# A change to a kernel

A Trainium2 kernel in Tile. Each change is traced through the code before it is run; then its result is given, and at the end why.

## The inputs

From the reference program:

~~~python
kernel_name = 'mk_prb_d1_jaxref_r4_77c99b'
_drawn_inputs = setup_inputs
def setup_inputs(seed: int=0):
    np.random.seed(seed)
    _w = jnp.asarray
    def _L0_attn_setup():
        import jax, jax.numpy as jnp
        import numpy as np
        B, N, D = (2, 512, 256)
        H, WS = (16, 128)
        DH = D // H
        HALF = WS // 2
        key = jax.random.key(seed)
        ks = jax.random.split(key, 5)
        return {'x': jax.random.normal(ks[0], (B, N, D), dtype=jnp.float32), 'Wqkv': jax.random.normal(ks[1], (D, 3 * D), dtype=jnp.float32) * 0.02, 'bqkv': jax.random.normal(ks[2], (3 * D,), dtype=jnp.float32) * 0.02, 'Wout': jax.random.normal(ks[3], (D, D), dtype=jnp.float32) * 0.02, 'bout': jax.random.normal(ks[4], (D,), dtype=jnp.float32) * 0.02}
    _L0_attn_in = _L0_attn_setup()
    def _L0_ffn_setup():
        import jax, jax.numpy as jnp
        import numpy as np
        NEG_INF = -1e+30
        def _moe_forward(x, router_w, router_b, w1, b1, w2, b2, top_k=2):
            B, S, D = x.shape
            E = router_w.shape[1]
            logits = jnp.einsum('bsd,de->bse', x, router_w) + router_b
            top_vals, top_idx = jax.lax.top_k(logits, top_k)
            keep = jax.nn.one_hot(top_idx, E, dtype=logits.dtype).sum(-2) > 0
            sparse_logits = jnp.where(keep, logits, NEG_INF)
            gating = jax.nn.softmax(sparse_logits, axis=-1)
            xf = x.reshape(-1, D)
            gf = gating.reshape(-1, E)
            h = jax.nn.relu(jnp.einsum('td,edh->eth', xf, w1) + b1[:, None, :])
            y = jnp.einsum('eth,ehd->etd', h, w2) + b2[:, None, :]
            out = jnp.einsum('etd,te->td', y, gf)
            return out.reshape(B, S, D)
        key = jax.random.key(seed)
        ks = jax.random.split(key, 5)
        B, S, D, E, H = (2, 512, 256, 8, 1024)
        scale = 0.02
        return {'x': jax.random.normal(ks[0], (B, S, D), dtype=jnp.float32), 'router_w': jax.random.normal(ks[1], (D, E), dtype=jnp.float32) * scale, 'router_b': jnp.zeros((E,), dtype=jnp.float32), 'w1': jax.random.normal(ks[2], (E, D, H), dtype=jnp.float32) * scale, 'b1': jnp.zeros((E, H), dtype=jnp.float32), 'w2': jax.random.normal(ks[3], (E, H, D), dtype=jnp.float32) * scale, 'b2': jnp.zeros((E, D), dtype=jnp.float32)}
    _L0_ffn_in = _L0_ffn_setup()
    _d = {'L0_attn_x': _L0_attn_in['x'], 'L0_attn_Wqkv': _L0_attn_in['Wqkv'], 'L0_attn_bqkv': _L0_attn_in['bqkv'], 'L0_attn_Wout': _L0_attn_in['Wout'], 'L0_attn_bout': _L0_attn_in['bout'], 'L0_ffn_router_w': _L0_ffn_in['router_w'], 'L0_ffn_router_b': _L0_ffn_in['router_b'], 'L0_ffn_w1': _L0_ffn_in['w1'], 'L0_ffn_b1': _L0_ffn_in['b1'], 'L0_ffn_w2': _L0_ffn_in['w2'], 'L0_ffn_b2': _L0_ffn_in['b2']}
    _x0 = _d['L0_attn_x']
    _d['L0_attn_x'] = jax.random.normal(jax.random.fold_in(jax.random.key(seed), 1), (8, 512, 256), dtype=_x0.dtype)
    del _x0
    return _d
def setup_inputs(seed=0):
    import zlib
    import numpy as np
    out = dict(_drawn_inputs(seed))
    spreads = {'L0_ffn_router_b': (0.0, 0.303), 'L0_ffn_b1': (0.0, 0.537), 'L0_ffn_b2': (0.0, 0.1)}
    factors = {'L0_attn_Wqkv': 6.085, 'L0_attn_bqkv': 7.665, 'L0_attn_Wout': 5.009, 'L0_attn_bout': 2.933}
    for name, (base, spread) in spreads.items():
        noise = np.random.default_rng([zlib.crc32(name.encode()), seed]).standard_normal(out[name].shape)
        drawn = base * np.exp(spread * noise) if base else spread * noise
        out[name] = jnp.asarray(drawn.astype(out[name].dtype))
    for name, factor in factors.items():
        out[name] = (out[name] * factor).astype(out[name].dtype)
    return out
~~~

## The kernel

This version passes the check below. Parts that the changes do not touch are left out, as marked.

~~~python
from contextlib import ExitStack, nullcontext
import concourse.bass as bass
import concourse.tile as tile
from concourse import mybir
from concourse.ap import dram_disjoint_views
from concourse.bass import ts
from concourse.masks import make_identity
from concourse._compat import with_exitstack
F32 = mybir.dt.float32
BF16 = mybir.dt.bfloat16
I32 = mybir.dt.int32
AF = mybir.ActivationFunctionType
ALU = mybir.AluOpType
AX = mybir.AxisListType
PSUM = bass.MemoryType.PSUM
DRAM = bass.MemoryType.DRAM
ORDER = mybir.DependencyInfo(mybir.DependencyClass.NoSync, mybir.DependencyReason.DATA)
@with_exitstack
def kernel_body(
    ctx: ExitStack,
# ... lines 21 to 32 left out
    out: bass.AP,
):
    nc = tc.nc
    B, N, D = x.shape
    E, _, HID = w1.shape
    P = 128
    NH, DH, HALF = 16, 16, 64
    KC = D // P
# ... lines 41 to 46 stand in the diff
    TILES = (TOPK * B * N + E * (TS - 1)) // TS
    SURE = TILES - 2
    THIRD = 44
    LN_EPS = 1e-5
    QSCALE = DH ** -0.5
    NEG = -1e30
    const = ctx.enter_context(tc.tile_pool(name="const", bufs=1))
    rows = ctx.enter_context(tc.tile_pool(name="rows", bufs=1))
    wpool = ctx.enter_context(tc.tile_pool(name="wpool", bufs=2))
    spool = ctx.enter_context(tc.tile_pool(name="spool", bufs=3))
# ... lines 57 to 64 stand in the diff
    dram = ctx.enter_context(tc.tile_pool(name="dram", bufs=1, space=DRAM))
    dr = ctx.enter_context(tc.tile_pool(name="dr", bufs=2, space=DRAM))
    ps_c = ctx.enter_context(tc.tile_pool(name="ps_c", bufs=2, space=PSUM))
    ps_t = ctx.enter_context(tc.tile_pool(name="ps_t", bufs=1, space=PSUM))
    ps_a = ctx.enter_context(tc.tile_pool(name="ps_a", bufs=1, space=PSUM))
    ps_m = ctx.enter_context(tc.tile_pool(name="ps_m", bufs=3, space=PSUM))
    pe_last = []
    def pe(op):
        if pe_last:
            tc.add_manual_dep(op.ins, pe_last.pop(), ORDER, reason="order of PE")
        pe_last.append(op.ins.name)
        return op
    def matmul(*args, **kwargs):
        return pe(nc.tensor.matmul(*args, **kwargs))
    def transpose(*args):
        return pe(nc.tensor.transpose(*args))
    xd = dram.tile([B * N, D], F32, tag="xd", name="xd")
    gd = dram.tile([1 + NA * TOPK * P, 1], F32, tag="gd", name="gd")
    b1d = dram.tile([E, P, HC], F32, tag="b1d", name="b1d")
    ctx.enter_context(
# ... lines 85 to 92 left out
    for b in range(B):
        if b % 2 == 0:
            pair = wpool.tile(
                [P, 2, NT, D], F32, tag=("w1", "w2")[b // 2 % 2], name=f"x_{b}"
            )
        xt[b] = pair[:, b % 2]
        nc.sync.dma_start(out=xt[b], in_=x[b].rearrange("(t p) d -> p t d", p=P))
    braw = const.tile([6, A, 32], F32, tag="braw", name="braw")
    for s in range(3):
        nc.scalar.dma_start(
            out=braw[2 * s : 2 * s + 2],
            in_=bqkv[s * D : (s + 1) * D].rearrange("(a i r) -> i a r", i=2, r=32),
        )
    rw = const.tile([P, KC, 32], F32, tag="rw", name="rw")
    nc.gpsimd.memset(rw.rearrange("p k e -> p (k e)"), 0.0)
    nc.scalar.dma_start(out=rw[:, :, 0:E], in_=router_w.rearrange("(k p) e -> p k e", p=P))
# ... lines 109 to 115 stand in the diff
    wo = const.tile([P, 2, D], F32, tag="wo", name="wo")
    bo = const.tile([P, D], F32, tag="bo", name="bo")
    def load_others():
        nc.sync.dma_start(out=b1raw, in_=b1.rearrange("e (c p) -> (e c) p", p=P))
        nc.sync.dma_start(
            out=wv, in_=wqkv[:, 2 * D : 3 * D].rearrange("(k p) m -> p k m", p=P)
        )
        for a in range(A):
            nc.sync.dma_start(
                out=wo[32 * a : 32 * a + 32],
                in_=wout[64 * a : 64 * a + 64].rearrange("(i r) m -> r i m", r=32),
            )
        nc.sync.dma_start(out=bo, in_=bout.partition_broadcast(P))
# ... lines 129 to 131 left out
    ident = const.tile([P, P], F32, tag="ident", name="ident")
    make_identity(nc, ident)
    col_i = const.tile([P, P], I32, tag="col_i", name="col_i")
    nc.gpsimd.iota(col_i, pattern=[[1, P]], base=0, channel_multiplier=0)
    cols = const.tile([P, P, 16], BF16, tag="cols", name="cols")
    one = const.tile([1, 1], F32, tag="one", name="one")
    nc.vector.memset(one, 1.0)
    nc.scalar.activation(one, one, AF.Sqrt)
    nc.scalar.copy(cols, col_i.unsqueeze(2).to_broadcast([P, P, 16]))
    num_i = const.tile([P, 2], I32, tag="num_i", name="num_i")
    nc.gpsimd.iota(num_i, pattern=[[P, 2]], base=0, channel_multiplier=1)
    place_i = const.tile([P, 1], I32, tag="place_i", name="place_i")
    nc.gpsimd.iota(place_i, pattern=[[0, 1]], base=0, channel_multiplier=1)
    desc = const.tile([P, E], F32, tag="desc", name="desc")
    for e in range(E):
        nc.gpsimd.memset(desc[:, e : e + 1], float(E - e))
    for k in range(KC):
        for s in range(2):
            nc.gpsimd.tensor_copy(
                wqk[:, k, s],
                raw[:, k, ts(s, D)].rearrange("p (a i r) -> p i a r", i=2, r=32),
# ... lines 153 to 155 left out
    after = const.tile([P, P], BF16, tag="after", name="after")
    nc.gpsimd.memset(after, -1.0)
    nc.gpsimd.affine_select(
        out=after, in_=after, pattern=[[-1, P]], compare_op=ALU.is_ge, fill=0.0,
        base=0, channel_multiplier=1,
    )
    goon = const.tile([P, E, NA], BF16, tag="goon", name="goon")
    nc.gpsimd.memset(goon.rearrange("p e n -> p (e n)"), 1.0)
# ... lines 164 to 228 stand in the diff
            nc.scalar.copy(wide_b[:, i, :], bqk[:, 2, i : i + 1].to_broadcast([P, P]))
        yield
        pm = ps_m.tile([P, 512], F32, tag="m", name="bo_")
        for i in range(2):
            matmul(pm[:, 0:D], wide_b[:, i, :], wo[:, i, :], start=(i == 0), stop=(i == 1))
        nc.vector.tensor_add(bo, bo, pm[:, 0:D])
        yield
    b1T = const.tile([P, E * HC], F32, tag="b1T", name="b1T")
    def turn_b1():
        pm = ps_m.tile([P, 512], F32, tag="m", name="b1ps")
        transpose(pm[:, 0 : E * HC], b1raw, ident[: E * HC, : E * HC])
        nc.scalar.copy(b1T, pm[:, 0 : E * HC])
# ... lines 241 to 246 left out
    hn = const.tile([P, NA * TOPK, 2], BF16, tag="hn", name="hn")
    colb = const.tile([P, (TILES + 1) // 2 * 2], BF16, tag="colb", name="colb")
    def columns():
# ... lines 250 to 252 left out
        for i in range(2):
            nc.vector.tensor_scalar(hn[:, :, i], col[:, 0 : NA * TOPK], 1.0, None, ALU.add)
        nc.vector.tensor_copy(colb, col_i[:, 0 : (TILES + 1) // 2 * 2])
    mv = const.tile([P, NA, 3], F32, tag="mv", name="mv")
    rstd = const.tile([P, NA], F32, tag="rstd", name="rstd")
    shift = const.tile([P, NA], F32, tag="shift", name="shift")
    lg = const.tile([P, NA, E], F32, tag="lg", name="lg")
    xnT, xns, turned, early = {}, {}, {}, {}
    def stats(b: int):
        for h in range(2):
            n = b * NT + 2 * h
# ... lines 264 to 267 left out
    def variances(lo: int, hi: int):
        c = slice(lo * NT, hi * NT)
        var = wk.tile([P, (hi - lo) * NT], F32, tag="var", name=f"var_{lo}")
        tmp = wk.tile([P, (hi - lo) * NT], F32, tag="tmp", name=f"tmp_{lo}")
        nc.vector.tensor_scalar(var, mv[:, c, 2], 1.0 / D, LN_EPS, ALU.mult, ALU.add)
        early[lo] = var, tmp
    def root(lo: int):
        var, tmp = early[lo]
        nc.scalar.activation(tmp, var, AF.Sqrt)
    def inverse(lo: int, hi: int):
        c = slice(lo * NT, hi * NT)
        var, tmp = early.pop(lo)
        r = rstd[:, c]
        nc.vector.reciprocal(r, tmp)
        nc.vector.tensor_mul(tmp, r, r)
        nc.vector.scalar_tensor_tensor(tmp, tmp, -0.5, var, ALU.mult, ALU.mult)
        nc.vector.scalar_tensor_tensor(r, tmp, 1.5, r, ALU.add, ALU.mult)
        nc.vector.scalar_tensor_tensor(shift[:, c], mv[:, c, 1], -1.0, r, ALU.mult, ALU.mult)
    def norm(u: int, by_dve: bool):
        b, h = u // 2, u % 2
        if h == 0:
            xns[b] = io.tile([P, NT, D], F32, tag="xn", name=f"xn_{b}")
            xnT[b] = rows.tile([P, KC, N], F32, tag=f"r{b}", name=f"xnT_{b}")
        for t in (2 * h, 2 * h + 1):
            i = b * NT + t
            if by_dve and t % 2 == 1:
                nc.vector.tensor_scalar(
                    xns[b][:, t, :], xt[b][:, t, :], rstd[:, i : i + 1], shift[:, i : i + 1],
                    ALU.mult, ALU.add,
                )
            else:
                nc.scalar.activation(
                    xns[b][:, t, :], xt[b][:, t, :], AF.Identity, bias=shift[:, i : i + 1],
                    scale=rstd[:, i : i + 1],
                )
        if h == 1:
            nc.sync.dma_start(
                out=xd[b * N : (b + 1) * N].rearrange("(t p) d -> p t d", p=P), in_=xns[b]
            )
        if u % 3 < 2:
            pm = ps_c.tile([P, 2, KC, P], F32, tag="c", name=f"xt_{u}")
        else:
            pm = ps_a.tile([P, 2, KC, P], F32, tag="av", name=f"xt_{u}")
        for n in range(2):
            for k in range(KC):
                transpose(pm[:, n, k, :], xns[b][:, 2 * h + n, ts(k, P)], ident)
        turned[u] = pm
    def keep(u: int, by_act: bool):
        b, h = u // 2, u % 2
        to = xnT[b][:, :, ts(h, 2 * P)].rearrange("p k (n q) -> p k n q", n=2)
        of = turned.pop(u).rearrange("p n k q -> p k n q")
        if by_act:
            nc.scalar.copy(to, of)
        else:
            nc.vector.tensor_copy(to, of)
    wide = {}
    early_tile = o_pool.tile([P, 2, N], F32, tag="o", name="early")
    scratch = early_tile.rearrange("p j q -> p (j q)")
    def logits(b: int):
        pm = ps_m.tile([P, 512], F32, tag="m", name=f"lg_{b}")
        for k in range(KC):
            for t in range(NT):
                matmul(
                    pm[32 * t : 32 * t + 32, 0:P], rw[:, k, :], xnT[b][:, k, ts(t, P)],
                    start=(k == 0), stop=(k == KC - 1), skip_group_check=True,
                )
        wide[b] = pm
    def keep_logits(b: int):
        pm = wide[b]
        wide[b] = scratch[:, ts(b % 2, P)]
        nc.scalar.copy(wide[b], pm[:, 0:P])
    def turn_logits(b: int):
        pm = ps_m.tile([P, 512], F32, tag="m", name=f"lt_{b}")
        transpose(pm[:, 0:P], wide.pop(b), ident)
        wide[b] = pm
    def add_bias(b: int):
        pm = wide.pop(b)
        nc.vector.tensor_add(
            lg[:, b * NT : (b + 1) * NT, :],
            pm[:, 0:P].rearrange("p (t e) -> p t e", e=32)[:, :, 0:E],
            rb.unsqueeze(1).to_broadcast([P, NT, E]),
        )
    tok = const.tile([P, TILES], I32, tag="tok", name="tok")
    dest = const.tile([P, TILES], I32, tag="dest", name="dest")
    gate = const.tile([P, TILES], I32, tag="gate", name="gate")
    eid = const.tile([P, TILES], I32, tag="eid", name="eid")
    filled = const.tile([P, 1], I32, tag="filled", name="filled")
# ... lines 355 to 362 stand in the diff
        n = (hi - lo) * NT
        full = [P, n, E]
        def over(t):
            return t.unsqueeze(2).to_broadcast(full)
        pr = wk.tile([P, n], F32, tag="small", name=f"small_{lo}")
        pri, l2 = (
            scratch[:, (2 + m) * P : (2 + m) * P + n * E].rearrange("p (n e) -> p n e", e=E)
            for m in range(2)
        )
        for k, src in enumerate((lg[:, c], l2)):
# ... lines 373 to 375 left out
            nc.vector.tensor_tensor(pri, src, over(mx), ALU.is_equal)
            yield
            nc.vector.tensor_mul(pri, pri, desc.unsqueeze(1).to_broadcast(full))
# ... lines 379 to 381 left out
            nc.vector.tensor_tensor(sel[:, k, c], pri, over(pr), ALU.is_equal)
            yield
            if k == 0:
                nc.vector.scalar_tensor_tensor(l2, sel[:, 0, c], NEG, lg[:, c], ALU.mult, ALU.add)
                yield
        nc.vector.tensor_add(
            took[:, :, c].rearrange("p e n -> p n e"), sel[:, 0, c], sel[:, 1, c]
        )
        yield
    def share_out():
        e2 = wk.tile([P, NA], F32, tag="e2", name="e2")
        nc.gpsimd.tensor_sub(e2, best[:, 1], best[:, 0])
        yield
        nc.scalar.activation(e2, e2, AF.Exp)
        nc.gpsimd.tensor_scalar(g1, e2, 1.0, None, ALU.add)
        yield
        nc.vector.reciprocal(g1, g1)
# ... lines 399 to 402 left out
    def route():
        upto = wk1.tile([P, E, NA], BF16, tag="upto", name="upto")
        nc.vector.tensor_tensor_scan(
            upto.rearrange("p e n -> p (e n)"), goon.rearrange("p e n -> p (e n)"),
            took.rearrange("p e n -> p (e n)"), 0.0, ALU.mult, ALU.add,
        )
        both = ps_t.tile([P, 2, 512], F32, tag="t", name="ranks")
        total = both[:, 0]
        matmul(total[:, 0:E], ones, upto[:, :, NA - 1], start=True, stop=True)
        rank = both[:, 1, 0 : NA * E]
# ... lines 413 to 417 left out
        for s in range(2):
            dense(1, s, by_act=True)
        for t in (2, 3):
            vals(0, t)
        size_i = wk1.tile([P, E], I32, tag="size_i", name="size_i")
        size = wk1.tile([P, E], F32, tag="size", name="size")
        end = wk1.tile([P, E], F32, tag="end", name="end")
        base = wk1.tile([P, E], F32, tag="base", name="base")
        nc.vector.tensor_scalar(size_i, total[:, 0:E], float(TS - 1), None, ALU.add)
# ... lines 427 to 430 left out
        nc.vector.tensor_tensor_scan(end, ones[:, 0:E], size, 0.0, ALU.mult, ALU.add)
        nc.vector.tensor_sub(base, end, size)
        where = scratch[:, 4 * P : 6 * P].rearrange("p (n e) -> p n e", e=E)
        nc.vector.tensor_add(where, rank, base.unsqueeze(1).to_broadcast([P, NA, E]))
        first = wk1.tile([P, 2, E], F32, tag="first", name="first")
        nc.vector.tensor_mul(sel, sel, where.unsqueeze(1).to_broadcast([P, TOPK, NA, E]))
        slot = wk1.tile([P, TOPK * NA], I32, tag="slot", name="slot")
# ... lines 438 to 440 left out
        part = wk1.tile([P, TOPK * NA], BF16, tag="part", name="part")
# ... lines 442 to 444 left out
        inv = ps_m.tile([P, 512], F32, tag="m", name="inv")
        inv = inv[:, 0 : 2 * TILES]
# ... lines 447 to 450 left out
        def one_hots(c: int):
            tl = io.tile([P, 8 * D], BF16, tag="xn", name=f"tl_{c}")
            tl = tl[:, 0 : 3 * C * 2 * W].rearrange("p (s n t) -> p s n t", s=3, n=C)
            full = [P, C, W, 2]
# ... lines 455 to 551 left out
    def destinations():
        size, ends, row, inv = (late[n] for n in ("size", "ends", "row", "inv"))
# ... lines 554 to 587 left out
    tiles = {}
# ... lines 589 to 606 left out
        tiles[i].update(tg=tg)
    def third(i: int):
        return i >= THIRD and i % 3 == 2
    def spare(b: int, name: str):
        return rows.tile([P, KC, N], F32, tag=f"r{b}", name=name).rearrange("p k n -> p (k n)")
# ... lines 612 to 615 left out
    def load_1(i: int):
# ... lines 617 to 619 left out
        if third(i):
            t1 = [spare(k, f"w1_{i}_{k}") for k in range(KC)]
            for k in range(KC):
                nc.sync.dma_start(out=t1[k], in_=from_[:, k])
        else:
            t = wpool.tile([P, KC, HID], F32, tag="w1", name=f"w1_{i}")
            nc.sync.dma_start(out=t, in_=from_)
            t1 = [t[:, k] for k in range(KC)]
        tb = spool.tile([P, HC], F32, tag="b1", name=f"b1_{i}")
        nc.sync.dma_start(out=tb, in_=b1d[bass.ds(e, 1)].rearrange("o p c -> p (o c)"))
        tiles.setdefault(i, {}).update(e=e, t1=t1, tb=tb)
    def load_2(i: int):
# ... lines 632 to 634 left out
        if third(i):
            n = N * KC // D
            s["t2"] = []
            for h in range(HC // n):
                t = spare(KC + h, f"w2_{i}_{h}").rearrange("p (c d) -> p c d", d=D)
                dma = nc.sync.dma_start(out=t, in_=from_[:, ts(h, n)])
                s["t2"] += [t[:, c] for c in range(n)]
        else:
            t = wpool.tile([P, HC, D], F32, tag="w2", name=f"w2_{i}")
            dma = nc.sync.dma_start(out=t, in_=from_)
            s["t2"] = [t[:, c] for c in range(HC)]
        loaded.append(dma.ins)
        s["td"] = spool.tile([P, D], F32, tag="b2", name=f"b2_{i}")
        nc.sync.dma_start(
            out=s["td"], in_=b2[bass.ds(e, 1)].rearrange("o d -> (o d)").partition_broadcast(P)
        )
    def turn(i: int):
        s = tiles[i]
        px = ps_m.tile([P, KC, TS], F32, tag="m", name=f"px_{i}")
        for k in range(KC):
            transpose(px[:, k, :], s["tx"][:, ts(k, P)], ident)
        s["xT"] = hid.tile([P, KC, TS], F32, tag="xT", name=f"xT_{i}")
        nc.vector.tensor_copy(s["xT"], px)
    def first_layer(i: int, part: int):
        s = tiles[i]
        if part == 0:
            s["hT"] = hid.tile([P, HC, TS], F32, tag="hT", name=f"hT_{i}")
        ph = ps_m.tile([P, HC // 2, TS], F32, tag="m", name=f"h_{i}_{part}")
        for n in range(HC // 2):
            c = part * HC // 2 + n
            for k in range(KC):
                matmul(
                    ph[:, n, :], s["t1"][k][:, ts(c, P)], s["xT"][:, k, :],
                    start=(k == 0), stop=(k == KC - 1),
# ... lines 669 to 677 stand in the diff
        for c in range(HC):
            matmul(
                py[:, 0:D], s["hT"][:, c, :], s["t2"][c],
                start=(c == 0), stop=(c == HC - 1),
            )
        b2g = hid.tile([P, D], F32, tag="b2g", name=f"b2g_{i}")
        nc.scalar.activation(b2g, s["td"], AF.Identity, scale=s["tg"])
        yo = hid.tile([P, D], F32, tag="yo", name=f"yo_{i}")
        nc.vector.scalar_tensor_tensor(yo, py[:, 0:D], s["tg"], b2g, ALU.mult, ALU.add)
        nc.gpsimd.indirect_dma_start(
# ... lines 688 to 691 left out
            compute_op=ALU.add,
        )
    def expert_pieces():
        out_ = [(1, lambda: turn(0))]
        for i in range(SURE + 1):
            if i < SURE:
                out_.append((9, lambda i=i: (
# ... lines 699 to 701 left out
            if i > 0:
                out_.append((16, lambda i=i: (
                    second_layer(i - 1), ahead(load_2, i - 1, SURE),
                )))
            if i < SURE:
                out_.append((8, lambda i=i: (
                    first_layer(i, 1), ahead(load_1, i, SURE),
                )))
        return out_
# ... lines 711 to 721 left out
            second_layer(i)
    def start_experts():
        for i in range(3):
            gather(i)
        for i in range(3):
            gather_gates(i)
    PAIRS = 2 * B
# ... lines 729 to 743 stand in the diff
        for k in steps:
            if k == KC:
                continue
            matmul(
                pm, wqk[:, k, s, i].rearrange("p a r -> p (a r)"), xnT[b][:, k, :],
                start=(k == 0), stop=(k == KC - 1),
# ... lines 750 to 922 stand in the diff
            sums[b] = io.tile([P, NT, D], F32, tag="xn", name=f"sum_{b}")
# ... lines 924 to 930 stand in the diff
        if qb == NT - 1:
            nc.gpsimd.dma_start(
                out=out[b].rearrange("(t p) d -> p t d", p=P), in_=sums[b], accum_op=ALU.add
            )
    def search(u: int):
        if u < 8 * PAIRS:
            maxima(u // 8, u % 8)
# ... lines 938 to 943 left out
    def pick(n: int):
        for _ in range(n):
            if picking and next(picking[0], True):
                picking.pop(0)
# ... lines 948 to 951 left out
    for u in range(UNITS + 3):
# ... lines 953 to 959 left out
        for n in STATS.get(u, ()):
# ... lines 961 to 965 left out
        if 0 < u <= UNITS:
            keep(u - 1, by_act=u < 7 or u in (9, 11, 13, UNITS))
# ... lines 968 to 985 left out
        if u == 11:
            picking.append(choose(0, 4))
        if u == 15:
            picking.append(choose(4, 6))
        if u >= 11:
            pick(3 if u < 15 else 4)
    dense(0, 0, by_act=True)
    pick(99)
    add_bias(B - 1)
    for _ in choose(6, B):
        pass
    for b in (6, 7):
        start_result(b)
    dense(0, 1)
    for t in (0, 1):
# ... lines 1001 to 1012 stand in the diff
        out_ = [[], []]
# ... lines 1014 to 1021 stand in the diff
        if 0 <= p < PAIRS - 2 and r < 2 and (p, r) != (0, 0):
# ... lines 1023 to 1033 stand in the diff
    share = (size - LAST - 52) / (2 * ROUNDS - 2)
    sofar = 0
    behind = []
    for n in range(ROUNDS):
        p, r = n // 4 - 1, n % 4
# ... lines 1039 to 1073 stand in the diff
    for _, f in pieces:
        f()
    with tc.If(nc.values_load(filled[0:1, 0:1], min_val=0, max_val=TILES * TS) > SURE * TS):
        last_tiles()
_INS = [
    "L0_attn_x", "L0_attn_Wqkv", "L0_attn_bqkv", "L0_attn_Wout", "L0_attn_bout",
    "L0_ffn_router_w", "L0_ffn_router_b", "L0_ffn_w1", "L0_ffn_b1", "L0_ffn_w2", "L0_ffn_b2",
]
_OUTS = [((8, 512, 256), "float32")]
def kernel(**inputs):
# ... lines 1084 to 1090 left out
    for name in _INS:
        a = _np.ascontiguousarray(inputs[name])
        arrays[f"in_{name}_dram"] = a
        args.append(
            nc.dram_tensor(
                f"in_{name}_dram", a.shape, _mybir.dt.from_np(a.dtype), kind="ExternalInput"
            ).ap()
        )
    for i, (shape, dtype) in enumerate(_OUTS):
        dt = _mybir.dt.from_np(_np.dtype(dtype))
        args.append(nc.dram_tensor(f"out_{i}_dram", shape, dt, kind="ExternalOutput").ap())
# ... lines 1102 to 1104 left out
    got = tuple(r.results[0][f"out_{i}_dram"] for i in range(len(_OUTS)))
    return got[0]
~~~

## The check

Each version is built for the chip and then run in the instruction-level simulator with its race detector on. The run must end, and the outputs must be finite and agree with the reference within bounds. A version can fail by a data race, a semaphore race, a deadlock, NaN or inf, wrong values, a read of memory that it has not written, or a refusal by the build. The simulator fills memory that was never written with NaN and refuses most reads of bytes that still belong to an earlier tile. Tile gives a tile its slot at its first write; tiles of one tag take their slots in the order in which the code first writes them, while other ready work may be reordered; a deadlock over slots is found when the kernel is built.

## Change 1, to the kernel above

~~~diff
--- before.py
+++ after.py
@@ -41,6 +41,7 @@
     NT = N // P
     NA = B * NT
     HC = HID // P
+    BK, NB = 64, N // 64
     A, G = 4, 4
     TOPK = 2
     TS = 128
@@ -57,8 +58,8 @@
     wk1 = ctx.enter_context(tc.tile_pool(name="wk1", bufs=1))
     wk = ctx.enter_context(tc.tile_pool(name="wk", bufs=2))
     p_pool = ctx.enter_context(tc.tile_pool(name="p_pool", bufs=3))
-    qk_pool = ctx.enter_context(tc.tile_pool(name="qk_pool", bufs=3))
-    o_pool = ctx.enter_context(tc.tile_pool(name="o_pool", bufs=4))
+    qk_pool = ctx.enter_context(tc.tile_pool(name="qk_pool", bufs=2))
+    o_pool = ctx.enter_context(tc.tile_pool(name="o_pool", bufs=6))
     gate_pool = ctx.enter_context(tc.tile_pool(name="gate_pool", bufs=6))
     io = ctx.enter_context(tc.tile_pool(name="io", bufs=3))
     hid = ctx.enter_context(tc.tile_pool(name="hid", bufs=2))
@@ -109,7 +110,7 @@
     rb = const.tile([P, E], F32, tag="rb", name="rb")
     nc.scalar.dma_start(out=rb, in_=router_b.partition_broadcast(P))
     wqk = const.tile([P, KC, 2, 2, A, 32], F32, tag="wqk", name="wqk")
-    raw = p_pool.tile([P, KC, 2 * D], F32, tag="p", name="raw")
+    raw = o_pool.tile([P, KC, 2 * D], F32, tag="o", name="raw")
     nc.scalar.dma_start(out=raw, in_=wqkv[:, 0 : 2 * D].rearrange("(k p) m -> p k m", p=P))
     wv = const.tile([P, KC, D], F32, tag="wv", name="wv")
     b1raw = const.tile([E * HC, P], F32, tag="b1raw", name="b1raw")
@@ -164,65 +165,46 @@
     nc.gpsimd.memset(goon[:, :, 0:1], 0.0)
     zero = const.tile([1, 1], F32, tag="zero", name="zero")
     nc.gpsimd.memset(zero, 0.0)
-    mask = const.tile([P, 2 * P], F32, tag="mask", name="mask")
+    mask = const.tile([P, 3 * BK], F32, tag="mask", name="mask")
     nc.gpsimd.memset(mask, 0.0)
-    nc.gpsimd.affine_select(
-        out=mask, in_=mask, pattern=[[1, 2 * P]], compare_op=ALU.is_ge, fill=NEG,
-        base=0, channel_multiplier=-1,
-    )
-    nc.gpsimd.affine_select(
-        out=mask, in_=mask, pattern=[[-1, 2 * P]], compare_op=ALU.is_ge, fill=NEG,
-        base=2 * HALF, channel_multiplier=1,
-    )
+    for j in range(2):
+        m = mask[ts(j, BK)]
+        nc.gpsimd.affine_select(
+            out=m, in_=m, pattern=[[1, 3 * BK]], compare_op=ALU.is_ge, fill=NEG,
+            base=0, channel_multiplier=-1,
+        )
+        nc.gpsimd.affine_select(
+            out=m, in_=m, pattern=[[-1, 3 * BK]], compare_op=ALU.is_ge, fill=NEG,
+            base=2 * HALF, channel_multiplier=1,
+        )
     nc.sync.dma_start(out=gd[0:1], in_=zero)
-    vA, nms = [], []
-    bc = wk1.tile([P, 2, N], F32, tag="bc", name="bc")
+    vA = []
+    most = [wk1.tile([P, 2, 2, A, NB // 2], F32, tag=f"nm{n}", name=f"nm{n}") for n in range(2)]
+    bc = wk1.tile([P, N], F32, tag="bc", name="bc")
     def clear():
         for i in range(2):
-            t = wk1.tile([P, NT, NH // 2, 2, 32], F32, tag=f"vA{i}", name=f"vA{i}")
-            nc.gpsimd.memset(t.rearrange("p t h j c -> p (t h j c)"), 0.0)
-            nc.gpsimd.memset(t[:, :, :, 0, DH : DH + 1], 1.0)
-            nc.gpsimd.memset(t[:, :, :, 1, 0:1], 1.0)
+            t = wk1.tile([P, NB, NH // 2, 32], F32, tag=f"vA{i}", name=f"vA{i}")
+            nc.gpsimd.memset(t.rearrange("p t h c -> p (t h c)"), 0.0)
             vA.append(t)
-        for n in range(2):
-            t = wk1.tile([P, NT, A, 32], F32, tag=f"nm{n}", name=f"nm{n}")
-            nc.gpsimd.memset(t.rearrange("p t a r -> p (t a r)"), 0.0)
-            nms.append(t)
-        nc.gpsimd.memset(bc.rearrange("p j q -> p (j q)"), 0.0)
-    ROW = [DH, 0]
     place = const.tile([P, 1], F32, tag="place", name="place")
     at = const.tile([P, 2], F32, tag="at", name="at")
     qat = const.tile([P, 2], F32, tag="qat", name="qat")
-    hot = const.tile([P, 2], F32, tag="hot", name="hot")
     bqk = const.tile([P, 3, 2], F32, tag="bqk", name="bqk")
-    kb_ = const.tile([P, 2, 2], F32, tag="kb", name="kb")
     qb_ = const.tile([P, 2, 2], F32, tag="qb", name="qb")
     def places():
         nc.vector.tensor_scalar(place_i, place_i, 31, None, ALU.bitwise_and)
         nc.vector.tensor_copy(place, place_i)
         for j, op in enumerate((ALU.is_lt, ALU.is_ge)):
             nc.vector.tensor_scalar(at[:, j : j + 1], place, float(DH), None, op)
-            nc.vector.tensor_scalar(hot[:, j : j + 1], place, float(ROW[j]), None, ALU.is_equal)
         nc.vector.tensor_scalar(qat, at, QSCALE, None, ALU.mult)
-    choice = const.tile([P, 2, P], F32, tag="choice", name="choice")
-    def choices():
-        nc.vector.memset(choice.rearrange("p j m -> p (j m)"), 0.0)
-        for j in range(2):
-            for a in range(A):
-                nc.vector.tensor_copy(
-                    choice[32 * a : 32 * a + 32, j, 32 * a : 32 * a + 32],
-                    hot[32 * a : 32 * a + 32, j : j + 1].to_broadcast([32, 32]),
-                )
     def qk_bias():
         bps = ps_m.tile([P, 512], F32, tag="m", name="bps")
         transpose(bps[:, 0:6], braw.rearrange("q a r -> q (a r)"), ident[:6, :6])
         nc.scalar.copy(bqk.rearrange("p s i -> p (s i)"), bps[:, 0:6])
         full = [P, 2, 2]
-        for to, s, by in ((kb_, 1, at), (qb_, 0, qat)):
-            nc.vector.tensor_mul(
-                to, bqk[:, s].unsqueeze(2).to_broadcast(full), by.unsqueeze(1).to_broadcast(full)
-            )
-        nc.vector.tensor_add(kb_, kb_, hot.unsqueeze(1).to_broadcast(full))
+        nc.vector.tensor_mul(
+            qb_, bqk[:, 0].unsqueeze(2).to_broadcast(full), qat.unsqueeze(1).to_broadcast(full)
+        )
     def out_bias():
         wide_b = wk1.tile([P, 2, P], F32, tag="bv", name="bv")
         for i in range(2):
@@ -355,8 +337,7 @@
     gates = const.tile([P, TOPK, NA], F32, tag="gates", name="gates")
     best = const.tile([P, TOPK, NA], F32, tag="best", name="best")
     g1, g2 = gates[:, 0], gates[:, 1]
-    sel = p_pool.tile([P, 2, TOPK, NA, E], F32, tag="p", name="sel")
-    sel = sel[:, 0]
+    sel = p_pool.tile([P, TOPK, NA, E], F32, tag="p", name="sel")
     took = wk1.tile([P, E, NA], BF16, tag="took", name="took")
     def choose(lo: int, hi: int):
         c = slice(lo * NT, hi * NT)
@@ -669,9 +650,14 @@
                 )
         for n in range(HC // 2):
             c = part * HC // 2 + n
-            nc.scalar.activation(
-                s["hT"][:, c, :], ph[:, n, :], AF.Relu, bias=s["tb"][:, c : c + 1]
-            )
+            if part == 0:
+                nc.scalar.activation(
+                    s["hT"][:, c, :], ph[:, n, :], AF.Relu, bias=s["tb"][:, c : c + 1]
+                )
+            else:
+                nc.vector.tensor_scalar(
+                    s["hT"][:, c, :], ph[:, n, :], s["tb"][:, c : c + 1], 0.0, ALU.add, ALU.max
+                )
     def second_layer(i: int):
         s = tiles.pop(i)
         py = ps_m.tile([P, 512], F32, tag="m", name=f"y_{i}")
@@ -729,15 +715,16 @@
     qk = {}
     outs = {}
     def reach(t: int):
-        lo, hi = max(0, t * P - HALF), min(N, (t + 1) * P + HALF)
-        return lo, hi, lo - (t * P - HALF)
+        lo, hi = max(0, (t - 1) * BK), min(N, (t + 2) * BK)
+        return lo, hi, lo - (t - 1) * BK
     opening = {}
     def dense(p: int, s: int, by_act: bool = False, steps=range(KC + 1)):
         b, i = p // 2, p % 2
-        if s == 0 and 0 in steps:
-            qk[p] = tuple(
-                qk_pool.tile([P, 2, N], F32, tag=n, name=f"{n}_{p}") for n in ("q", "k")
-            )
+        if 0 in steps:
+            if s == 0:
+                qk[p, 0] = qk_pool.tile([P, NB, 2, BK], F32, tag="q", name=f"q_{p}")
+            else:
+                qk[p, 1] = qk_pool.tile([P, N], F32, tag="k", name=f"k_{p}")
         if 0 in steps:
             opening[p, s] = ps_m.tile([P, N], F32, tag="m", name=f"qk_{p}_{s}")
         pm = opening[p, s]
@@ -750,173 +737,201 @@
             )
         if KC not in steps:
             return
+        if s == 1:
+            nc.scalar.activation(qk[p, 1], pm, AF.Identity, bias=bqk[:, 1, i : i + 1])
+            return
         for j in range(2):
-            to = qk[p][s][:, j, :]
-            if s == 1:
+            to = qk[p, 0][:, :, j, :]
+            of = pm.rearrange("p (n q) -> p n q", q=BK)
+            if by_act:
                 nc.scalar.activation(
-                    to, pm, AF.Identity, bias=kb_[:, i, j : j + 1], scale=at[:, j : j + 1]
-                )
-            elif by_act:
-                nc.scalar.activation(
-                    to, pm, AF.Identity, bias=qb_[:, i, j : j + 1], scale=qat[:, j : j + 1]
+                    to, of, AF.Identity, bias=qb_[:, i, j : j + 1], scale=qat[:, j : j + 1]
                 )
             else:
                 nc.vector.tensor_scalar(
-                    to, pm, bqk[:, 0, i : i + 1], qat[:, j : j + 1], ALU.add, ALU.mult
-                )
+                    to, of, bqk[:, 0, i : i + 1], qat[:, j : j + 1], ALU.add, ALU.mult
+                )
+    keyed = {}
+    def other_way(p: int, step: int):
+        if step == 0:
+            q = qk_pool.tile([P, N], F32, tag="qf", name=f"qf_{p}")
+            k = qk_pool.tile([P, NB, 2, BK], F32, tag="kh", name=f"kh_{p}")
+            keyed[p] = q, k
+            of = qk[p, 0]
+            nc.vector.tensor_add(
+                q.rearrange("p (n q) -> p n q", q=BK), of[:, :, 0, :], of[:, :, 1, :]
+            )
+        else:
+            j = step - 1
+            nc.scalar.activation(
+                keyed[p][1][:, :, j, :], qk[p, 1].rearrange("p (n q) -> p n q", q=BK),
+                AF.Identity, scale=at[:, j : j + 1],
+            )
     def vals(b: int, t: int):
         pm = ps_m.tile([P, 512], F32, tag="m", name=f"v_{b}_{t}")
-        for k in range(KC):
-            matmul(
-                pm[:, 0:D], xnT[b][:, k, ts(t, P)], wv[:, k, :],
-                start=(k == 0), stop=(k == KC - 1),
-            )
-        to = vA[b % 2][:, t].rearrange("p h j c -> p h (j c)").rearrange(
-            "p h (u d) -> p h u d", d=DH
-        )[:, :, 0:4:3, :]
-        nc.scalar.copy(to, pm[:, 0:D].rearrange("p (h j d) -> p h j d", j=2, d=DH))
-    first = [(h, j, ah) for h in range(2) for j in range(2) for ah in range(2)]
-    second = [(j, h, ah) for j in range(2) for h in range(2) for ah in range(2)]
+        for n in range(2):
+            for k in range(KC):
+                for j in range(2):
+                    matmul(
+                        pm[ts(j, BK), ts(n, P)], xnT[b][:, k, ts(2 * t + n, BK)],
+                        wv[:, k, :].rearrange("p (h j d) -> p h j d", j=2, d=DH)[:, :, j, :],
+                        start=(k == 0), stop=(k == KC - 1), skip_group_check=True,
+                    )
+        for j in range(2):
+            to = vA[b % 2][ts(j, BK), ts(t, 2), :, ts(j, DH)]
+            of = pm[ts(j, BK), 0 : 2 * P].rearrange("p (n h d) -> p n h d", n=2, d=DH)
+            if j == 0:
+                nc.scalar.copy(to, of)
+            else:
+                nc.vector.tensor_copy(to, of)
+    pending = []
     def maxima(p: int, n: int):
-        half, j, ah = first[n]
-        q, k = qk[p]
+        t, ah = n // 2, n % 2
+        q, k = qk[p, 0], qk[p, 1]
         sc = []
         for c in range(2):
-            sc.append(ps_c.tile([P, 2, 2 * P], F32, tag="c", name=f"sc_{p}_{n}_{c}"))
+            sc.append(ps_c.tile([P, 512], F32, tag="c", name=f"sc_{p}_{n}_{c}"))
+            sc[c] = sc[c][:, 0 : 6 * BK].rearrange("p (i k) -> p i k", i=2)
         for i in range(2):
-            qb = 2 * half + i
+            qb = 2 * t + i
             lo, hi, off = reach(qb)
             for c in range(2):
                 r = 32 * (2 * ah + c)
                 matmul(
-                    sc[c][:, i, 0 : hi - lo], q[r : r + 32, j, ts(qb, P)],
-                    k[r : r + 32, j, lo:hi], start=True, stop=True,
-                )
+                    sc[c][:, i, off : off + hi - lo],
+                    q[r : r + 32, qb].rearrange("r j q -> r (j q)"),
+                    k[r : r + 32, lo:hi], start=True, stop=True,
+                )
+        less = wk.tile([P, 2, 2, 3 * BK], F32, tag="less", name=f"less_{p}_{n}")
         for c in range(2):
             for i in range(2):
-                qb = 2 * half + i
+                qb = 2 * t + i
                 lo, hi, off = reach(qb)
-                junk = wk.tile([P, 2 * P], BF16, tag="junk", name=f"jk_{p}_{n}_{c}_{i}")
                 nc.vector.tensor_tensor_reduce(
-                    out=junk[:, 0 : hi - lo],
-                    in0=sc[c][:, i, 0 : hi - lo],
+                    out=less[:, c, i, off : off + hi - lo],
+                    in0=sc[c][:, i, off : off + hi - lo],
                     in1=mask[:, off : off + hi - lo],
                     scale=-1.0,
                     scalar=3.0e38,
                     op0=ALU.add,
                     op1=ALU.min,
-                    accum_out=nms[p % 2][:, qb, 2 * ah + c, ROW[j] : ROW[j] + 1],
-                )
+                    accum_out=most[p % 2][:, qb // 4, 0, 2 * ah + c, qb % 4 : qb % 4 + 1],
+                )
+        pending.append((p, n, less))
+    def add_up():
+        while pending:
+            p, n, less = pending.pop(0)
+            t, ah = n // 2, n % 2
+            for c in range(2):
+                for i in range(2):
+                    qb = 2 * t + i
+                    lo, hi, off = reach(qb)
+                    both = most[p % 2][:, qb // 4, :, 2 * ah + c, qb % 4 : qb % 4 + 1]
+                    one = less[:, c, i, off : off + hi - lo]
+                    nc.scalar.activation(
+                        one, one, AF.Exp, bias=both[:, 0], scale=-1.0, accum_out=both[:, 1]
+                    )
+    memory, spread = {}, {}
+    def invert(p: int, half: int):
+        s = most[p % 2][:, half, 1].rearrange("p a n -> p (a n)")
+        nc.vector.reciprocal(s, s)
     def put_maxima(p: int, half: int):
-        pm = ps_m.tile([P, 2 * P], F32, tag="m", name=f"nt_{p}_{half}")
-        for i in range(2):
-            transpose(
-                pm[:, ts(i, P)],
-                nms[p % 2][:, 2 * half + i].rearrange("p a r -> p (a r)"), ident,
-            )
+        if half == 0:
+            memory[p] = dr.tile([2, 2, 2, A, N // 2], F32, tag="d", name=f"d_{p}")
+        pm = ps_m.tile([P, 512], F32, tag="m", name=f"nt_{p}_{half}")
+        transpose(
+            pm[0:32, 0:P], most[p % 2][:, half].rearrange("p k a n -> p (k a n)"), ident
+        )
+        t = wk1.tile([32, P], F32, tag="nt", name=f"nt_{p}_{half}")
+        nc.vector.tensor_copy(t, pm[0:32, 0:P])
+        for kind in range(2):
+            nc.sync.dma_start(
+                out=memory[p][half, kind].rearrange("j a (n q) -> (a n) j q", q=BK),
+                in_=t[ts(kind, 16)].rearrange("r (j q) -> r j q", j=2),
+            )
+    def spread_maxima(p: int, half: int):
+        t = spread[p, half] = o_pool.tile([P, A, N // 2], F32, tag="o", name=f"mx_{p}_{half}")
         for j in range(2):
-            to = qk[p][0][:, j, ts(half, 2 * P)]
-            nc.vector.scalar_tensor_tensor(
-                to, pm, at[:, 1 - j : 2 - j], to, ALU.mult, ALU.add
-            )
+            nc.sync.dma_start(
+                out=t[ts(j, BK)].rearrange("p a q -> p (a q)"),
+                in_=memory[p][half, 0, j].rearrange("a q -> (a q)").partition_broadcast(BK),
+            )
+    def spread_inverses(p: int):
+        d = memory.pop(p)
+        for a in range(A):
+            for j in range(2):
+                r = 32 * a + DH * j
+                nc.sync.dma_start(
+                    out=bc[r : r + DH].rearrange("p (h q) -> p h q", h=2),
+                    in_=d[:, 1, j, a].partition_broadcast(DH),
+                )
     weights = {}
     def weigh(p: int, n: int):
-        j, half, ah = second[n]
-        q, k = qk[p]
-        st = ps_t.tile([P, 2, 2, 2 * P], F32, tag="t", name=f"st_{p}_{n}")
+        t, ah = n // 2, n % 2
+        q, k = keyed[p]
+        st = ps_t.tile([P, 2, 512], F32, tag="t", name=f"st_{p}_{n}")
+        st = st[:, :, 0 : 6 * BK].rearrange("p c (i q) -> p c i q", i=2)
+        w = weights[p, n] = p_pool.tile([P, 2, 2, 3 * BK], F32, tag="p", name=f"p_{p}_{n}")
         for i in range(2):
-            kb = 2 * half + i
+            kb = 2 * t + i
             lo, hi, off = reach(kb)
             for c in range(2):
                 r = 32 * (2 * ah + c)
                 matmul(
-                    st[:, c, i, off : off + hi - lo], k[r : r + 32, j, ts(kb, P)],
-                    q[r : r + 32, j, lo:hi], start=True, stop=True,
-                )
-        w = weights[p, n] = p_pool.tile([P, 2, 2, 2 * P], F32, tag="p", name=f"p_{p}_{n}")
-        cut = slice(HALF, 4 * P) if half == 0 else slice(0, 4 * P - HALF)
-        nc.scalar.activation(
-            w.rearrange("k c i q -> k c (i q)")[:, :, cut],
-            st.rearrange("k c i q -> k c (i q)")[:, :, cut],
-            AF.Exp,
-        )
+                    st[:, c, i, off : off + hi - lo],
+                    k[r : r + 32, kb].rearrange("r j q -> r (j q)"),
+                    q[r : r + 32, lo:hi], start=True, stop=True,
+                )
+        H = N // 2
         for i in range(2):
-            lo, hi, off = reach(2 * half + i)
-            end = off + hi - lo
-            one = w[:, :, i, off:P]
+            kb = 2 * t + i
+            lo, hi, off = reach(kb)
+            for half in range(2):
+                a, z = max(lo, half * H), min(hi, (half + 1) * H)
+                if a < z:
+                    o = slice(off + a - lo, off + z - lo)
+                    nc.vector.tensor_add(
+                        w[:, :, i, o], st[:, :, i, o],
+                        spread[p, half][:, ts(ah, 2), a - half * H : z - half * H],
+                    )
+        cut = slice(BK if t == 0 else 0, 6 * BK - (BK if t == NB // 2 - 1 else 0))
+        flat = w.rearrange("k c i q -> k c (i q)")[:, :, cut]
+        nc.scalar.activation(flat, flat, AF.Exp)
+        for j in range(2):
+            front = w[ts(j, BK), :, 1 if t == 0 else 0 :, 0:BK]
             nc.gpsimd.affine_select(
-                out=one, in_=one, pattern=[[0, 2], [1, P - off]], compare_op=ALU.is_ge,
-                fill=0.0, base=off, channel_multiplier=-1,
-            )
-            two = w[:, :, i, P:end]
+                out=front, in_=front, pattern=[[0, 2], [0, front.shape[2]], [1, BK]],
+                compare_op=ALU.is_ge, fill=0.0, base=0, channel_multiplier=-1,
+            )
+            back = w[ts(j, BK), :, 0 : 1 if t == NB // 2 - 1 else 2, 2 * BK : 3 * BK]
             nc.gpsimd.affine_select(
-                out=two, in_=two, pattern=[[0, 2], [-1, end - P]], compare_op=ALU.is_ge,
-                fill=0.0, base=0, channel_multiplier=1,
+                out=back, in_=back, pattern=[[0, 2], [0, back.shape[2]], [-1, BK]],
+                compare_op=ALU.is_ge, fill=0.0, base=0, channel_multiplier=1,
             )
     av = {}
     def values(p: int, n: int):
-        j, half, ah = second[n]
+        t, ah = n // 2, n % 2
         b, pair = p // 2, p % 2
-        if half == 0 and ah == 0:
-            av[p, j] = ps_a.tile([P, N], F32, tag="av", name=f"av_{p}_{j}")
+        if n == 0:
+            av[p] = ps_a.tile([P, N], F32, tag="av", name=f"av_{p}")
         w = weights.pop((p, n))
         for i in range(2):
-            kb = 2 * half + i
+            kb = 2 * t + i
             lo, hi, off = reach(kb)
             for c in range(2):
                 a = 2 * ah + c
                 matmul(
-                    av[p, j][32 * a : 32 * a + 32, lo:hi],
-                    vA[b % 2][:, kb, 2 * a + pair, j, :],
+                    av[p][32 * a : 32 * a + 32, lo:hi],
+                    vA[b % 2][:, kb, 2 * a + pair, :],
                     w[:, c, i, off : off + hi - lo],
                     start=(kb == 0),
-                    stop=(kb == NT - 1),
+                    stop=(kb == NB - 1),
                     skip_group_check=True,
                 )
-        if half == 1 and ah == 1:
-            if j == 0:
-                outs[p] = o_pool.tile([P, 2, N], F32, tag="o", name=f"o_{p}")
-            nc.scalar.copy(outs[p][:, j, :], av.pop((p, j)))
-    parts = {}
-    def put_sums(p: int):
-        d1 = dr.tile([A, 2, N], F32, tag="d1", name=f"d1_{p}")
-        for j in range(2):
-            r = DH * (1 - j)
-            nc.sync.dma_start(out=d1[:, j], in_=outs[p][r : P : 32, j, :])
-        parts[p] = d1
-    def gather_sums(p: int):
-        rs = wk.tile([P, A * 2 * N // P], F32, tag="rs", name=f"rs_{p}")
-        nc.sync.dma_start(out=rs, in_=parts[p].rearrange("a j (s r) -> (a j s) r", r=32))
-        parts[p] = rs
-    def invert(p: int):
-        nc.vector.reciprocal(parts[p], parts[p])
-    def put_inverses(p: int):
-        d2 = dr.tile([A, 2, N], F32, tag="d2", name=f"d2_{p}")
-        nc.sync.dma_start(out=d2.rearrange("a j (s r) -> (a j s) r", r=32), in_=parts[p])
-        parts[p] = d2
-    def spread_inverses(p: int):
-        d2 = parts.pop(p)
-        for a in range(A):
-            for j in range(2):
-                r = 32 * a + DH * j
-                nc.sync.dma_start(
-                    out=bc[r : r + DH, j, :], in_=d2[a, j].partition_broadcast(DH)
-                )
-    def scale(p: int):
-        o = outs[p]
-        nc.vector.tensor_mul(o, o, bc)
-        nc.vector.tensor_add(o[:, 0, :], o[:, 0, :], o[:, 1, :])
-    def scale_at_once(p: int, j: int):
-        o = outs[p]
-        pm = ps_m.tile([P, N], F32, tag="m", name=f"den_{p}_{j}")
-        matmul(pm, choice[:, j, :], o[:, j, :], start=True, stop=True)
-        inv = bc[:, j, :]
-        nc.vector.reciprocal(inv, pm)
-        nc.vector.scalar_tensor_tensor(
-            o[:, j, :], o[:, j, :], at[:, j : j + 1], inv, ALU.mult, ALU.mult
-        )
-        if j == 1:
-            nc.vector.tensor_add(o[:, 0, :], o[:, 0, :], o[:, 1, :])
+        if n == 7:
+            if pair == 0:
+                outs[b] = o_pool.tile([P, 2, N], F32, tag="o", name=f"o_{b}")
+            nc.vector.tensor_mul(outs[b][:, pair, :], av.pop(p), bc)
     sums = {}
     def project(b: int, qb: int):
         if qb == 0:
@@ -924,7 +939,7 @@
         po = ps_m.tile([P, 512], F32, tag="m", name=f"po_{b}_{qb}")
         for i in range(2):
             matmul(
-                po[:, 0:D], outs[2 * b + i][:, 0, ts(qb, P)], wo[:, i, :],
+                po[:, 0:D], outs[b][:, i, ts(qb, P)], wo[:, i, :],
                 start=(i == 0), stop=(i == 1),
             )
         nc.vector.tensor_add(sums[b][:, qb, :], po[:, 0:D], bo)
@@ -1001,12 +1016,14 @@
         vals(0, t)
     route()
     start_experts()
-    search(0)
-    dense(2, 0, by_act=True)
+    for u in range(3):
+        search(u)
+        add_up()
+        if u == 0:
+            dense(2, 0, by_act=True)
     pieces = expert_pieces()
     pieces.pop(0)[1]()
     ROUNDS = 4 * (PAIRS + 1) + 1
-    divide = {1: gather_sums, 2: invert, 3: put_inverses, 4: spread_inverses, 6: scale}
     LAST = 66
     bias = out_bias()
     def others(p: int, r: int):
@@ -1014,8 +1031,6 @@
         if p == -1 and r == 1:
             out_[0].append((0, lambda: next(bias)))
             out_[1].append((4, lambda: next(bias)))
-        if p == -1 and r == 2:
-            out_[0].append((0, choices))
         if p == -1 and r == 0:
             out_[0].append((0, free_rows))
             out_[1].append((2, destinations))
@@ -1023,11 +1038,26 @@
             out_[r % 2].append((8, lambda: dense(p + 2, r)))
         if 2 <= p < PAIRS - 2 and r in (1, 2):
             out_[r % 2].append((4, lambda: vals(p // 2 + 1, 2 * (p % 2) + r - 1)))
-        if 1 < p < PAIRS and p % 2 == 1:
-            if r >= 2:
-                for h in range(2):
-                    out_[h].append((4, lambda h=h: project(p // 2 - 1, 2 * r - 4 + h)))
+        if 1 < p < PAIRS and p % 2 == 0 and r >= 2:
+            for h in range(2):
+                qb = 2 * (r - 2) + h
+                out_[h].append((4, lambda qb=qb: project(p // 2 - 1, qb)))
         return out_
+    def between(m: int):
+        for p in range(PAIRS):
+            for half in range(2):
+                step = m - 8 * p - 4 * half
+                if step == 1:
+                    invert(p, half)
+                if step == 2:
+                    put_maxima(p, half)
+                if step == 4:
+                    spread_maxima(p, half)
+            step = m - 8 * p
+            if 5 <= step < 8:
+                other_way(p, step - 5)
+            if step == 12:
+                spread_inverses(p)
     work = [others(n // 4 - 1, n % 4) for n in range(ROUNDS)]
     size = sum(c for c, _ in pieces)
     size += sum(c for w in work for h in w for c, _ in h)
@@ -1039,35 +1069,25 @@
         for part in range(2 if n < ROUNDS - 1 else 1):
             if 0 <= p < PAIRS:
                 weigh(p, 2 * r + part)
-            search(2 * n + part + 1)
+            search(2 * n + part + 3)
             if part == 0:
-                ended = [pv for pv, nv in behind if nv == 7]
                 for pv, nv in behind:
                     values(pv, nv)
                 behind = [(p, 2 * r), (p, 2 * r + 1)] if 0 <= p < PAIRS else []
-                for pv in ended:
-                    if pv < PAIRS - 1:
-                        put_sums(pv)
             for c, f in work[n][part]:
                 f()
                 sofar += c
+            add_up()
+            between(2 * n + part)
             if n == ROUNDS - 1:
                 break
-            step = divide.get(2 * r + part)
-            if p > 0 and step:
-                step(p - 1)
             while pieces and sofar + pieces[0][0] / 2 < (2 * n + part + 1) * share:
                 c, f = pieces.pop(0)
                 f()
                 sofar += c
-            if part == 0 and r % 2 == 1 and p + 1 < PAIRS:
-                put_maxima(p + 1, r // 2)
     def until(left: int):
         while sum(c for c, _ in pieces) > left:
             pieces.pop(0)[1]()
-    for j, left in enumerate((LAST + 44, LAST + 26)):
-        until(left)
-        scale_at_once(PAIRS - 1, j)
     until(LAST)
     for qb in range(NT):
         project(B - 1, qb)
~~~

### Trace

1. The hunks in order.
   - BK=64 and NB=8 are added. qk_pool goes 3→2, o_pool 4→6, and `raw` moves from tag "p" to "o".
   - The mask becomes [P,192], built in two partition halves.
   - vA becomes [P,8,8,32], `most` replaces nms, bc shrinks to [P,N]; hot, kb_ and choice go.
   - `sel` loses a dimension.
   - Half of the relu moves to VectorE.
   - dense, other_way, vals, maxima, add_up, invert, put_maxima, the spreads, weigh, values and project are rewritten around 64-wide blocks with j stacked on partitions.
   - The driver searches three ahead and calls `between(m)`.

2. Mask. Query q of block t against key column kk, at (t-1)·64+kk, has difference kk-64-q. The two selects demand kk-q>=0 and 128-kk+q>=0, which is |difference|<=64. This counts the channel from the slice's first partition. The Trainium skill does not say how that count starts for a slice at partition 64, so a small doubt remains.

3. Scores in `maxima`. lhsT is `q[r:r+32, qb]` flattened to 128 columns (j,q), zeroed outside head j by qat; rhs is the full k with bias. Output partition (j,q) is therefore head j's score. Block 0 gives lo=0, hi=128, off=64; block 3 gives 128..320, off 0; block 7 gives 384..512, off 0. Row tiles c=0 and c=1 share a bank? No: `sc.append(ps_c.tile([P, 512]...` gives each its own bank, as the skill's PSUM page requires of different row tiles. In weigh, `st[:, c` puts each c in its own 2 KiB bank.

4. Softmax sums. `less` holds -(s+mask), and the minimum is -max. Exp with scale -1 and that bias gives exp(s-max), and a masked entry gives 0. `most` is indexed [half, kind, a, n]; after four searches all 32 columns of a half are written. Last search of half h of pair p is u=8p+4h+3, which runs at m=8p+4h; add_up follows it in that m; invert comes at +1 and put_maxima at +2. The transpose reads no unwritten column.

5. DRAM hop. Transposed rows are kind·16+a·4+n with columns (j,q). The destination "j a (n q) -> (a n) j q" has strides 256 for a and 64 for n, and 4·64=256, so the merge is legal. `spread_maxima` returns -max for (j,a,q) on partitions 64j..64j+63. Inverses cover rows 32a+16j, 16 rows each, all 128 of bc, over both halves of q. So removing the memset of bc leaves no gap.

6. When is each spread needed? weigh(p,n) runs at m=8p+8+n. Half 0 is spread at 8p+4. Half 1 is spread at 8p+8, after weigh(p,0) in code order. weigh(p,0) and (p,1) use kb 0 and 1, with hi at most 192, so `if a < z` skips half 1. The first user is kb=3 (128..320), n=2, m=8p+10. The key exists by then.

7. weigh masks. At t=0, columns from 64 of i=0 through 384 are written, and `cut` starts at 64; at t=3 it ends at 320. Front demands x>=p and back p>=x, which again is distance <=64. The front slice skips i=0 at t=0, and the back slice skips i=1 at t=3. No unwritten weight is read. Unmasked scores outside the window exceed the max only by tens, so exp stays finite before the fill.

8. Values. vals writes vA partitions 64j.. and columns 16j.., with the rest zero from clear's memset. In its bank n=1's start clears bits only after n=0's chain ended, and j splits quadrants. In `values`, each a owns a quadrant; kb=0 starts it and clears the bank's bits there, kb=1 adds on 0:128 and overwrites 128:192, and so on. By the skill's has_written rule the sums are right. Output rows 32a+16j+d match wo and bc. values(p,7) at m=8p+16 reads bc written at 8p+12; the next bc write is 8p+20. For p=15 these are m=136 and 132, both inside the 69 rounds.

9. outs[b] is written at m=16b+16 and 16b+24, and projected at 16b+28..30; b=7 comes after the loop. Of tag "o", at most two outs and about three spreads are live together, within six.

10. p_pool: two weights behind plus the new one make three, and values frees two before the next. wk "less": two buffers, each drained by add_up before the next but one.

11. qk_pool with 2. Tiles q_0 and q_1 exist when `dense(2, 0, by_act=True)` runs after search(0), yet q_0 is still read by maxima(0,1..7) up to m=4 and by other_way(0,0) at m=5. So q_2's first write must wait for later code. Does it close a cycle? The two blocked ScalarE writes hold one "m" PSUM tile. Work up to m=5 uses "m" tiles for px, h, y, bo_ and nt, on a PE order fixed by `pe`. `inv` is also held until destinations at m=1, leaving one "m" slot until then. The tiles seen are each evacuated before the next is required, and slots come from whichever is free. Nothing up to m=5 reads q_2; its first reader is maxima(2,0) at m=13. ScalarE work behind it is ready and can be reordered past. The lines of destinations are left out, so a second simultaneous "m" tile there cannot be excluded.

12. Other reuses: k_2 is written at m=11, after k_0's last read at 7. q_3 comes at m=16, after q_1's last read at 13. qf and kh of p are read until 8p+15 and replaced at 8p+21 or later.

13. The relu on VectorE, add bias then max 0, equals the activation. Every two-input VectorE instruction here has at most one PSUM tensor. GpSimd touches only SBUF.

14. Space: o +8 KiB, p -3, less and junk about +5, nms -3.5, bc -2, choice -1; a net near +3.5 KiB. The total cannot be formed from the printed lines.

15. Weighing: arithmetic, indices and lifetimes agree throughout. The riskiest access is the early write of q_2 with two slots. It is closed by its first reader being at m=13 while q_0's last reader, `if 5 <= step < 8` in between, needs nothing of q_2. A deadlock there is the chief remaining risk, then space. A pass is forecast.

Verdict before the run: it passes the check (chance of passing: 69 in 100).

### Result

The version deadlocked.

~~~text
DeadlockException: Deadlock detected!
Tile q_2_956 (needed by I-960, InstActivation from kernel.py::747) is waiting for a slot of tag 'q' of pool 'qk_pool' (bufs=2); all of that tag's slots are held by q_0_591, q_1_648.
Tile w1_2_1069 (needed by I-1070, InstDMACopy from kernel.py::607) is waiting for a slot of tag 'w1' of pool 'wpool' (bufs=2); all of that tag's slots are held by w1_0_747, w1_1_841.
Tile less_0_3_1003 (needed by I-1004, InstCustomDveAnt from kernel.py::810) is waiting for a slot of tag 'less' of pool 'wk' (bufs=2); all of that tag's slots are held by less_0_1_968, less_0_2_983.
Tile h_0_1_1047 (needed by I-1048, InstMatmult from kernel.py::79) is waiting for a slot of tag 'm' of pool 'ps_m' (bufs=3); all of that tag's slots are held by h_0_0_1021, px_1_1034, qk_2_0_957.
If the tiles on a line above must be live at the same time, raise bufs= for their tag or give some of them another tag.
  line 1122, in kernel: with _tile.TileContext(nc) as tc:
~~~

## Trying a fix

The q line is the root: q_2 waits while q_0 and q_1 fill the two slots of tag 'q'. `dense(2, 0, by_act=True)` runs after search(0), but q_0 is still read by maxima(0,7) at m=4 and `other_way(0, 0)` at m=5. Step 11 lets ScalarE work pass the blocked copy. The message contradicts that: less_0_1 and less_0_2, whose readers are ScalarE exps, still hold 'less', and h_0_0, px_1 and qk_2_0 hold 'm'. Those exps produce what the release of q_0 needs. The cut from `bufs=3` to 2 set this off. A repair must write q_2 after m=5 and before maxima(2,0) at m=13. The regular slot of others at m=8, from which (0, 0) was excluded, fits and needs no SBUF.

~~~diff
--- before.py
+++ after.py
@@ -1020,6 +1020,4 @@
         search(u)
         add_up()
-        if u == 0:
-            dense(2, 0, by_act=True)
     pieces = expert_pieces()
     pieces.pop(0)[1]()
@@ -1035,5 +1033,5 @@
             out_[0].append((0, free_rows))
             out_[1].append((2, destinations))
-        if 0 <= p < PAIRS - 2 and r < 2 and (p, r) != (0, 0):
+        if 0 <= p < PAIRS - 2 and r < 2:
             out_[r % 2].append((8, lambda: dense(p + 2, r)))
         if 2 <= p < PAIRS - 2 and r in (1, 2):
~~~

q_2 is now written at m=8, after q_0's last reader at m=5, and k_2 still at m=11, both before maxima(2,0) at m=13. Later pairs keep the same spacing: q_3 at m=16 follows q_1's last read at m=13. The piece budget grows by 8, which only shifts expert work slightly. No buffer is added. Left-out lines, the SBUF total and faults the early deadlock hid remain the risks. Chance of passing: 77 in 100.

The patched version passed the check.

The run confirms that writing q_2 at m=8 ends the deadlock, and that space and values hold; the patched version was not run on a chip. The patch cures the fault for the check. It gives up the head start of dense(2,0) and its ScalarE copy, since the regular call leaves `by_act` False. The two hunks were tested only together. "A repair must write q_2 after m=5" is too strong: a third `q` slot would also let the early write stand, if space allows.

## Why change 1 failed

The deciding rule is that Tile releases a tile's slot only after all of the tile's accesses, and that a first write waiting for a slot can hold back later work of its own engine where that engine's order is fixed, as `manual_schedule` fixes ScalarE's here. The first half shows in the message's "held by", the second in `less_0_1` and `less_0_2`, which stay held although their readers, the Exps, need nothing of the new tile. Before the change `qk_pool` had `bufs=3`, so the early write found a free slot and did not wait for `q_0`.

On a chip. The build stops while the instructions are being ordered, so no program exists and nothing reaches a chip.

The trace in hindsight. Step 11 found the right write, the right slots and the right last reads, and then closed on "ScalarE work behind it is ready and can be reordered past". That was assumed. The possible reordering of ready work does not promise that the Exps overtake a blocked activation on their own engine.

It asked who reads q_2, when the question was whether q_0's remaining readers need anything behind q_2's write. Following maxima(0,3) to the slot that its output tile `less` needs, then to the `one, one, AF.Exp` in `add_up` that must free it from `less_0_1`, returns to ScalarE behind that write.

Step 10's "each drained by add_up before the next but one" holds in code order only. It treated those Exps as free to run. Step 15 repeats the false closure, resting on q_2's first reader.

Step 11's line that the "m" tiles "are each evacuated before the next is required" was false too: all three slots were still held when h_0_1 needed one, and `inv`, which the step counted as a holder, was not among them.

Step 9 has a slip without effect: with r=3 and h=1 the last projection of a b below 7 is at m=16b+31, not 16b+30.

To carry over. When a change cuts a tag's slots, or adds a buffer drained by another engine, take each first write that must wait for a slot and follow the old tile's remaining readers through their own output slots. If any of those is freed only by work coded behind the waiting write on the same engine, and that engine's order is fixed, as by `manual_schedule`, do not count on reordering to break the cycle.
